# A change to a kernel

A Trainium2 kernel in raw Bass. Each change is traced through the code before it is run; then its result is given, and at the end why.

## The inputs

From the reference program:

~~~python
kernel_name = 'mk_seq_preln_d2_jaxref_r8_099da6'
~~~

The reference program's inputs, by name, type and shape:

~~~text
L0_attn_u: float32 [1, 2048, 128]
L0_attn_W_in: float32 [1064, 128]
L0_attn_conv_w: float32 [288, 1, 4]
L0_attn_conv_b: float32 [288]
L0_attn_dt_bias: float32 [8]
L0_attn_A_log: float32 [8]
L0_attn_D_param: float32 [8]
L0_attn_ln_gamma: float32 [256]
L0_attn_ln_beta: float32 [256]
L0_attn_W_gate: float32 [256, 256]
L0_attn_b_gate: float32 [256]
L0_attn_W_out: float32 [128, 512]
L0_ffn_ln1_w: float32 [128]
L0_ffn_ln1_b: float32 [128]
L0_ffn_ln2_w: float32 [128]
L0_ffn_ln2_b: float32 [128]
L0_ffn_Wqkv: float32 [128, 384]
L0_ffn_bqkv: float32 [384]
L0_ffn_Wo: float32 [128, 128]
L0_ffn_bo: float32 [128]
L0_ffn_gate_W: float32 [128, 8]
L0_ffn_fc1_w: float32 [8, 512, 128]
L0_ffn_fc1_b: float32 [8, 512]
L0_ffn_fc2_w: float32 [8, 128, 512]
L0_ffn_fc2_b: float32 [8, 128]
L1_attn_in_proj_w: float32 [128, 512]
L1_attn_in_proj_b: float32 [512]
L1_attn_conv_w: float32 [256, 1, 4]
L1_attn_conv_b: float32 [256]
L1_attn_x_proj_w: float32 [256, 288]
L1_attn_x_proj_b: float32 [288]
L1_attn_dt_proj_w: float32 [16, 256]
L1_attn_dt_proj_b: float32 [256]
L1_attn_D: float32 [256]
L1_attn_out_proj_w: float32 [256, 128]
L1_attn_out_proj_b: float32 [128]
L1_ffn_w1_w: float32 [512, 128]
L1_ffn_w1_s: float32 [512]
L1_ffn_w2_w: float32 [512, 128]
L1_ffn_w2_s: float32 [512]
L1_ffn_h1_w: float32 [512, 512]
L1_ffn_h1_s: float32 [512]
L1_ffn_h2_w: float32 [512, 512]
L1_ffn_h2_s: float32 [512]
L1_ffn_w3_w: float32 [128, 512]
L1_ffn_w3_s: float32 [128]
~~~

## The kernel

This version passes the check below. Parts that the changes do not touch are left out, as marked.

~~~python
from contextlib import ExitStack
import concourse.bass as bass
from concourse import mybir
F32 = mybir.dt.float32
F32R = mybir.dt.float32r
BF16 = mybir.dt.bfloat16
ALU = mybir.AluOpType
ACT = mybir.ActivationFunctionType
AX = mybir.AxisListType
P = 128
T = 2048
D = 128
BLK = 512
NB = T // BLK
# ... lines 15 to 32 left out
XA, XB, BREP, CREP, DTREP, Z0A, Z0B, X0A, X0B = range(9)
PJ_ORDER = (BREP, CREP, DTREP, Z0A, Z0B, X0A, X0B, XA, XB)
PJ_ACT = (BREP, CREP, DTREP, Z0A, Z0B)
# ... lines 36 to 57 left out
class Fillings:
    def __init__(self, banks, names, emptied):
        self.banks, self.names, self.emptied = banks, names, emptied
        self.at = {name: n for n, name in enumerate(names)}
# ... lines 62 to 68 left out
def build(nc, a):
# ... lines 70 to 76 left out
    def sb(name, shape, dt, at=None):
        size = 4 if dt in (F32, F32R) else 2
        for s in shape[1:]:
            size *= s
        size = (size + 31) // 32 * 32
        if at is None:
            at = free[0]
            free[0] += size
        t = nc.alloc_sbuf_tensor_at(name, shape, dt, offset=at + BASE)
        t_end[name] = at + size
        return t
    t_end = {}
    BASE = (nc.sbuf_base + 31) // 32 * 32
    with ctx:
# ... lines 91 to 97 left out
        one = sb("one", [P, 1], F32)
# ... lines 99 to 101 left out
        ln_mv = sb("ln_mv", [P, TPB, 2], F32)
        ln_ve = sb("ln_ve", [P, 2, TPB], F32)
        ln_rs = sb("ln_rs", [P, 2, TPB], F32)
        xn = sb("xn", [P, TPB, D], F32)
        xT = [sb("xT_hi", [D, BLK], F32R), sb("xT_lo", [D, BLK], F32R)]
        SHARED = free[0]
        inner = sb("inner", [P, NT, D], F32)
        I_END = free[0]
        VW = HA * (HDA + 1)
        KZ_BYTES, QA_BYTES, V_BYTES = HA * BLK * 2, HA // 2 * BLK * 2, (NT * VW + 32) * 4
        KZ = [[I_END + (NB * half + b) * KZ_BYTES // 2 for b in range(NB)] for half in range(2)]
        QA = [I_END + NB * KZ_BYTES + b * QA_BYTES for b in range(NB)]
        V_AT = QA[0] + NB * QA_BYTES
        P_AT = V_AT + V_BYTES
        free[0] = KZ[0][0]
        cacc = sb("cacc", [P, 2, BLK], F32)
        wk = sb("wk", [P, CONV, DI], F32)
        assert free[0] <= KZ[0][1]
        free[0] = KZ[0][1]
        xs_even = sb("xs_even", [P, 4, BLK], F32)
        assert free[0] <= KZ[0][2]
        free[0] = KZ[0][2]
        edec = sb("edec", [P, 2, H0, P], F32)
        mdec = sb("mdec", [P, 2, H0, P], F32)
        assert free[0] <= KZ[1][0]
        free[0] = KZ[1][0]
        convin = sb("convin", [P, 2, CONV - 1 + BLK], F32)
        free[0] = max(free[0], KZ[1][1])
        dt, cs, ecs, bdec = ([sb(f"{n}_even", [P, BLK], F32)] for n in ("dt", "cs", "ecs", "bdec"))
        free[0] = max(free[0], KZ[1][2])
        cs_bc = sb("cs_bc", [P, CS_SLOTS, H0, P], F32)
        xdt = sb("xdt", [P, 2, H0, HD0], F32)
        stmp = sb("stmp", [P, DI], F32)
        dt_tok = sb("dt_tok", [P, 2, H0], F32)
        ncs_tok = sb("ncs_tok", [P, 2, H0], F32)
        yst = sb("yst", [P, TPB, 6], F32)
        ymv = sb("ymv", [P, TPB, 2], F32)
        assert free[0] <= QA[0]
        free[0] = QA[0]
        w_raw = sb("w_raw", [P, 9 * P], F32)
        x0T = sb("x0T", [D, CONV - 1 + BLK], F32)
        dtA = sb("dtA", [P, BLK], F32)
        y_fm_even = sb("y_fm_even", [P, 2, BLK], F32)
        cdec = [sb("cdec_even", [P, BLK], F32)]
        eb = sb("eb", [P, BLK], F32)
        skip = sb("skip", [P, 3, 2, BLK], F32)
        state = sb("state", [P, 2, DI], F32)
        bd_tok = sb("bd_tok", [P, 2, P], F32)
        assert free[0] <= V_AT, (free[0], V_AT)
        free[0] = P_AT
        wg_raw = sb("wg_raw", [P, 8, P], F32)
        dte = sb("dte", [P, BLK], F32)
        sz = sb("sz", [P, 2, BLK], F32)
        yn = sb("yn", [P, TPB, DI], F32)
        yg = sb("yg", [P, 2, BLK], F32)
        sg = sb("sg", [P, 2, BLK], F32)
        y2 = sb("y2", [P, 2, BLK], F32)
        tap_bc = sb("tap_bc", [P, CONV, DI], F32, at=t_end["y2"] - 4096)
        P_END = P_AT + 2 * 4 * 2 * BLK * 4
        assert free[0] <= P_END
        free[0] = P_END
        qk_parts = sb("qk_parts", [P, 2, 3, BLK], BF16)
        blank = sb("blank", [P, 2, BLK], BF16)
        free[0] = max(free[0], A_NEED)
        A_END = free[0]
        wqkv_raw = sb("wqkv_raw", [P, 3, P], F32)
        nx = sb("nx", [P, BLK], F32)
        pl_st = sb("pl_st", [P, TPB, 6], F32)
        pl_mv = sb("pl_mv", [P, TPB, 2], F32)
        pl_ve = sb("pl_ve", [P, 2, TPB], F32)
        pl_rs = sb("pl_rs", [P, 2, TPB], F32)
        wo = sb("wo", [P, D], F32)
        bv = sb("bv", [P, D], F32)
        bo = sb("bo", [P, D], F32)
        W_END = A_END + 6144
        assert free[0] <= W_END
        free[0] = W_END
        xs = [xs_even, sb("xs_odd", [P, 4, BLK], F32)]
        y_fm = [y_fm_even, sb("y_fm_odd", [P, 2, BLK], F32)]
        for bufs, n in ((dt, "dt"), (cs, "cs"), (ecs, "ecs"), (cdec, "cdec"), (bdec, "bdec")):
# ... lines 182 to 187 stand in the diff
        qa = sb("qa", [P, NB, HA // 2, BLK], BF16)
        v9 = sb("v9", [P, NT * VW + 32], F32)
        probs = sb("probs", [P, 2, 4, 2, BLK], F32)
        assert free[0] <= A_END, (free[0], A_END)
        assert free[0] == P_END
        free[0] = W_END + 11776
        mx = sb("mx", [P, 16, 4], F32)
        mneg = sb("mneg", [P, 2, 16], F32)
        mparts = sb("mparts", [P, 2, TPB, 2, 4], BF16)
        mrow = sb("mrow", [8, 2, BLK], BF16)
        o_sb = sb("o_sb", [P, BLK], F32)
        rden = sb("rden", [P, 2, TPB, 4, 1], F32)
        o_tok = sb("o_tok", [P, TPB, D], F32)
        o_fm = sb("o_fm", [P, BLK], F32)
        assert free[0] <= t_end["bdec_odd"], (free[0], t_end["bdec_odd"])
        free[0] = I_END
        nx2 = [sb("nx2_hi", [P, T], F32R), sb("nx2_lo", [P, T], F32R)]
        ew_raw, ew_hi, ew_lo = ([sb(f"ew_{part}0", [P, n, P], dt_)] for part, n, dt_ in
                                (("raw", 2 * FC, F32), ("hi", FC, F32R), ("lo", FC, F32R)))
        MOE_SB_AT = free[0]
        nx2f = sb("nx2f", [P, BLK], F32)
        above = sb("above", [P, TPB, NE, NE], F32)
        equal = sb("equal", [P, TPB, NE, NE], F32)
        moe_sb = sb("moe_sb", [P, 2, BLK], F32, at=MOE_SB_AT)
        assert t_end["moe_sb"] <= free[0]
        gates = sb("gates", [P, TPB, NE], F32)
        gw = sb("gw", [P, NE], F32)
        lower8 = sb("lower8", [P, NE, NE], F32)
        lg = sb("lg", [P, TPB, NE], F32)
        rank = sb("rank", [P, TPB, NE], F32)
        lgm = sb("lgm", [P, TPB, 1], F32)
        ex8 = sb("ex8", [P, TPB, NE], F32)
        b2 = sb("b2", [NE, D], F32)
        gate_bc = [sb("gate_bc0", [P, BLK], F32)]
        KZ_HALF = I_END + HA // 2 * T * 2
        assert free[0] <= KZ_HALF, (free[0], KZ_HALF)
        free[0] = KZ_HALF
        def expert_slot(slot):
            ew_raw.append(sb(f"ew_raw{slot}", [P, 2 * FC, P], F32))
            ew_hi.append(sb(f"ew_hi{slot}", [P, FC, P], F32R))
            ew_lo.append(sb(f"ew_lo{slot}", [P, FC, P], F32R))
        expert_slot(1)
        FRONT_AT = free[0]
        gT = sb("gT", [NE, T], F32, at=t_end["kz"])
        MOE_HIGH = 127232
        free[0] = MOE_HIGH
        hid = sb("hid", [P, HID_SLOTS, FC, BLK], F32)
        expert_slot(2)
        expert_slot(3)
        assert free[0] >= t_end["probs"]
        gate_bc += [sb(f"gate_bc{n}", [P, BLK], F32) for n in range(1, G_SLOTS)]
        assert free[0] <= A_END, (free[0], A_END)
        free[0] = W_END
        sw = sb("sw", [P, 14, P], F32)
        out1_b = sb("out1_b", [P, D], F32)
        sz1 = [sb("sz1_even", [P, 2, BLK], F32)]
        assert BASE + free[0] <= nc.sbuf_usable_end
        free[0] = SHARED
        N_FFN = 2 * HC + 2 * HC * HC + HC
        fw_raw = sb("fw_raw", [P, 2, 4, P], F32)
        fw = [sb("fw_hi", [P, N_FFN, P], F32R), sb("fw_lo", [P, N_FFN, P], F32R)]
        SCAN_AT = free[0]
        cin1 = sb("cin1", [P, 2, CONV - 1 + BLK], F32)
        sz1.append(sb("sz1_odd", [P, 2, BLK], F32))
        u1 = sb("u1", [P, 2, 2, BLK], F32)
        x1T = sb("x1T", [D, BLK], F32)
        xc = sb("xc", [P, 2, BLK], F32)
        dB = sb("dB", [P, BLK], F32)
        delta = sb("delta", [P, 2, 2, BLK], F32)
        du = sb("du", [P, 2, 2, BLK], F32)
        ln_nb = sb("ln_nb", [P, TPB], F32)
        assert SCAN_AT >= FRONT_AT and free[0] <= MOE_HIGH, (SCAN_AT, FRONT_AT, free[0], MOE_HIGH)
        b_bc = sb("b_bc", [P, B_SLOTS, B_ROWS, BLK], F32)
        drive = sb("drive", [P, DRIVE_SLOTS, 2, BLK], F32)
        hst = sb("hst", [P, HBUF, 2, BLK], F32)
        hlast = sb("hlast", [P, NS1, 2], F32)
        assert free[0] <= W_END, (free[0], W_END)
        free[0] = SCAN_AT
        fa = sb("fa", [P, 2, BLK], F32)
        fh = sb("fh", [P, HC, BLK], F32)
        fhs = [sb("fh_hi", [P, 3, HC, BLK], F32R), sb("fh_lo", [P, 3, HC, BLK], F32R)]
        fo = sb("fo", [P, 2, BLK], F32)
        assert free[0] <= W_END, (free[0], W_END)
        psum = ctx.enter_context(nc.psum_tensor("psum", [P, 8, BLK], F32))
        bank = [psum[:, i, :] for i in range(8)]
        s_pair = [psum[:, 0:2, :], psum[:, 2:4, :]]
        S = {n: sem(n) for n in """
            ln_var ln_rstd ln_turned ln_xn pj_act pj_dve xT_lo yn_done yg_done sg_done end_act x_mixed xT_hi
            pj_filled dec_done tok_dve turned m_done xs_ready e_done e_causal y_done state_done
            s_filled yt_filled yb_filled gate_filled out_filled conv_hist dt_done
            sz_ready cs_done eb_done conv_done y2_done y_var y_rstd cs_saved nx_ready parts_rest
            parts_mid qk_evac qk_filled v_done v_filled parts_done inner_ready q_saved k_saved v_ones blank_ready blank_saved in_rest
            bo_added mx_read mrow_done on_done back_copied att_done mx_filled mneg_done mrow_filled p_done
            s_scores pv_done o_copied tok_filled back_filled att_filled rden_done gate_in0 nx2_split lg_done
            gT_done gelu_done moe_added nx2_ready lg_filled gates_done gT_filled lgm_done ex8_done ew_split
            gate_in1 hid_filled slot_in2 down_done hid_gated slot_in3 ew_split_hi gate_in2 moe_copied
            moe_turned moe_pool_consts in_moe c_in_read c_u_read c_db_read c_dt_read b_saved c_mixed
            c_in_filled c_tap c_db_filled c_u_filled c_dt_filled xc_ready y1_ready
            decay_done drive_done delta_ready scanned summed hlast_done c_out_filled x1_done
            in_sw f_a_done f_prod f_g_hi f_o_done f_added fw_split f_filled f_split f_turned f_hi fw_hi in_x
            in_win in_taps wk_ready in_wg in_wo stored pool_order consts act_order a_ready dve_order consts_r
            """.split()}
        def C(name, j=0, w=1):
            return cols[:, COL[name] + j:COL[name] + j + w]
        def ln_stats_dve(o, dve, u, src, double=False, wait=True):
            for i in range(TPB):
                o.did(dve.bn_stats(ln_st[:, i, :], src[:, i, :]))
            o.wait()
            for i in range(TPB):
                o.did(dve.bn_aggr(ln_mv[:, i, :], ln_st[:, i, :]))
            o.wait()
            if double:
                o.did(dve.tensor_scalar(ln_ve[:, 1, :], ln_mv[:, :, 1], 1.0 + EPS, EPS * EPS, ALU.mult, ALU.add))
            dve.tensor_scalar(ln_ve[:, 0, :], ln_mv[:, :, 1], EPS, None, ALU.add).then_inc(S["ln_var"], 1)
            if wait:
                dve.wait_ge(S["ln_rstd"], u + 1)
        def ln_apply_dve(dve, u, src, dst, which):
            if u >= 1:
                dve.wait_ge(S["ln_turned"], u)
            for i in range(TPB):
                ins = dve.tensor_scalar(dst[:, i, :], src[:, i, :], ln_mv[:, i, 0:1], ln_rs[:, which, i:i + 1],
                                        ALU.subtract, ALU.mult)
            ins.then_inc(S["ln_xn"], 1)
        def ln_pool(pool, u, double=False):
            pool.wait_ge(S["ln_var"], u + 1)
            w = 2 if double else 1
            pool.tensor_tensor(ln_rs[:, 0:w, :], ln_ve[:, 0:w, :], mhalf[:, 0:TPB * w].rearrange("p (w i) -> p w i", w=w),
                               ALU.pow).then_inc(S["ln_rstd"], 1)
        def ln_pe(pe, u, out):
            pe.wait_ge(S["ln_xn"], u + 1)
            for i in range(TPB):
                ins = pe.transpose(out[:, i * P:(i + 1) * P], xn[:, i, :], ident[:, :])
            ins.then_inc(S["ln_turned"], 1)
        def mm3(pe, out, w, x, start=True, stop=True):
            pe.matmul(out, w[1], x[0], start=start, stop=False, skip_group_check=True)
            pe.matmul(out, w[0], x[1], start=False, stop=False, skip_group_check=True)
            return pe.matmul(out, w[0], x[0], start=False, stop=stop, skip_group_check=True)
        G = NB * TPB
        def mixer_parts(g):
            b, c = divmod(g, TPB)
            parts = [("end", b - 2, 4), ("front", b, 4)] if c == 0 else [("end", b - 2, 5)] if c == 1 else []
            parts += [("front", b + 1, c), ("end", b - 1, c)]
            return [(what, at, n) for what, at, n in parts if 0 <= at < NB and not (what == "front" and at == 0)] \
                + prep_parts(g)
        def prep_parts(g):
            b, n = divmod(g - 10, TPB)
            return [("prep", b, n)] if 0 <= b < NB // 2 else []
        G_END = G + TPB + 2
        def norm_ahead(g):
            b, c = divmod(g + 1, TPB)
# ... lines 338 to 345 stand in the diff
                    ("prep", 2): [("pq", b, 0), ("pk", b, 0)], ("prep", 3): [("pv", b, 0)]}.get((what, n), [])
        def mixer_emptied(kind, b, j):
            if kind == "pj":
                return (S["pj_act"], 5 * b + PJ_ACT.index(j) + 1) if j in PJ_ACT else (S["xs_ready"], 4 * b + j + 3) if j <= XB \
                    else (S["pj_dve"], 2 * b + j - 6)
            return {"x": (S["xT_hi"], b + 1), "yt": (S["yn_done"], 2 * b + j + 1), "yb": (S["yg_done"], 2 * b + j + 1),
                    "gate": (S["sg_done"], 2 * b + j + 1), "out": (S["end_act"], b + 1),
                    "mix": (S["x_mixed"], b + 1), "px": (S["nx_ready"], b + 1), "pq": (S["qk_evac"], 2 * b + 1),
                    "pk": (S["qk_evac"], 2 * b + 2), "pv": (S["v_done"], b + 1)}[kind]
        ring = Fillings(bank[0:3] + bank[5:7], [name for n in range(5) for name in mixer_fills("front", 0, n)] +
                        [name for g in range(G_END) for part in mixer_parts(g) for name in mixer_fills(*part)], mixer_emptied)
        def front_pe(pe, b, part):
            if part == 0:
                ln_pe(pe, b, ring.take(pe, "x", b, 0))
            if part in (1, 2):
# ... lines 361 to 367 stand in the diff
                if b == 0:
                    pe.wait_ge(S["wk_ready"], CONV)
                for j in PJ_ORDER[7:9]:
                    out = ring.take(pe, "pj", b, j)
                    for k in range(CONV):
                        ins = pe.matmul(out[:, :], wk[:, k, j * P:(j + 1) * P], x0T[:, k:k + BLK], start=(k == 0), stop=(k == CONV - 1))
                    ins.then_inc(S["pj_filled"], 1)
        turn_a, turn_b = bank[3], bank[4]
        ys_bank = bank[7]
        def chunk_front_pe(pe, g):
            b, c = divmod(g, TPB)
            cc = slice(c * P, (c + 1) * P)
            pe.wait_ge(S["dec_done"], b + 1)
            if g >= 1:
                pe.wait_ge(S["tok_dve"], 4 * g - 1)
            pe.transpose(turn_a[:, 0:P], dt[b % 2][:, cc], ident[:, :])
            pe.transpose(turn_a[:, P:2 * P], cs[b % 2][:, cc], ident[:, :])
            pe.transpose(turn_a[:, 2 * P:3 * P], bdec[b % 2][:, cc], ident[:, :]).then_inc(S["turned"], 1)
            if g >= 1:
                pe.wait_ge(S["m_done"], 2 * g)
            pe.wait_ge(S["xs_ready"], 4 * b + 4)
            pe.transpose(turn_b[:, 0:P], xs[b % 2][:, 0, cc], ident[:, :])
            pe.transpose(turn_b[:, P:2 * P], xs[b % 2][:, 1, cc], ident[:, :])
            pe.matmul(turn_b[:, 2 * P:3 * P], xs[b % 2][0:NS0, 2, cc], xs[b % 2][0:NS0, 3, cc], start=True, stop=True).then_inc(S["turned"], 1)
        def chunk_back_pe(pe, g):
            b, c = divmod(g, TPB)
            cc = slice(c * P, (c + 1) * P)
            if g >= 1:
                pe.wait_ge(S["y_done"], g)
            for half in range(2):
                pe.wait_ge(S["m_done"], 2 * g + half + 1)
                for q in range(4):
                    h = 4 * half + q
                    pe.matmul(ys_bank[q * HD0:(q + 1) * HD0, half * P:(half + 1) * P], xdt[:, g % 2, h, :],
                              mdec[:, g % 2, h, :], start=(half == 0), stop=False, skip_group_check=True)
            pe.wait_ge(S["state_done"], g + 1)
            for half in range(2):
                ins = pe.matmul(ys_bank[:, half * P:(half + 1) * P], state[:, g % 2, half * P:(half + 1) * P],
                                cdec[b % 2][:, cc], start=False, stop=True, skip_group_check=True)
            pe.matmul(ys_bank[:, 2 * P:4 * P], bd_tok[:, g % 2, :], xdt[:, g % 2, :, :].rearrange("p h d -> p (h d)"),
                      start=True, stop=True).then_inc(S["s_filled"], 1)
        def end_pe(pe, b, part):
            if part == 0:
                pe.wait_ge(S["y_done"], TPB * (b + 1))
                for pair in range(2):
                    out = ring.take(pe, "yt", b, pair)
                    for i in range(2):
                        for half in range(2):
                            ins = pe.transpose(out[:, (2 * i + half) * P:(2 * i + half + 1) * P],
                                               y_fm[b % 2][:, half, (2 * pair + i) * P:(2 * pair + i + 1) * P], ident[:, :])
                    ins.then_inc(S["yt_filled"], 1)
            elif part == TURN_Y[b]:
                pe.wait_ge(S["yn_done"], 2 * b + 2)
                for half in range(2):
                    out = ring.take(pe, "yb", b, half)
                    for i in range(TPB):
                        ins = pe.transpose(out[:, i * P:(i + 1) * P], yn[:, i, half * P:(half + 1) * P], ident[:, :])
                    ins.then_inc(S["yb_filled"], 1)
            elif part == 3:
                pe.wait_ge(S["yg_done"], 2 * b + 2)
                if b == 0:
                    pe.wait_ge(S["in_wg"], 16)
                for m in range(2):
                    out = ring.take(pe, "gate", b, m)
                    for k in range(2):
                        ins = pe.matmul(out[:, :], wg_raw[:, 2 * k + m, :], yg[:, k, :], start=(k == 0), stop=(k == 1))
                    ins.then_inc(S["gate_filled"], 1)
            elif part == 4:
                pe.wait_ge(S["pj_dve"], 2 * b + 2)
                pe.wait_ge(S["y2_done"], b + 1)
                out = ring.take(pe, "out", b, 0)
                for k in range(4):
                    src = skip[:, b % 3, k, :] if k < 2 else y2[:, k - 2, :]
                    ins = pe.matmul(out[:, :], wg_raw[:, 4 + k, :], src, start=(k == 0), stop=(k == 3))
                ins.then_inc(S["out_filled"], 1)
            elif part == 5:
                out = ring.take(pe, "mix", b, 0)
                pe.wait_ge(S["end_act"], b + 1)
                for i in range(TPB):
                    ins = pe.transpose(out[:, i * P:(i + 1) * P], dte[:, i * P:(i + 1) * P], ident[:, :])
                ins.then_inc(S["out_filled"], 1)
        def front_act(o, act, b, part):
            def pj(j):
                act.wait_ge(S["pj_filled"], 9 * b + PJ_ORDER.index(j) + 1)
                return ring.bank("pj", b, j)[:, :]
            if part == 0:
                act.wait_ge(S["ln_turned"], b + 1)
                if b == 0:
                    act.wait_ge(S["consts"], 1)
                    act.activation(x0T[:, 0:CONV - 1], one[:, 0:1].broadcast_to([P, CONV - 1]), ACT.Copy, scale=0.0)
                else:
                    act.wait_ge(S["pj_filled"], 9 * b)
                    act.wait_ge(S["xT_hi"], b)
                    o.did(act.activation(x0T[:, 0:CONV - 1], x0T[:, BLK:], ACT.Copy))
                    o.wait()
                act.activation(x0T[:, CONV - 1:], ring.bank("x", b, 0)[:, :], ACT.Copy).then_inc(S["xT_hi"], 1)
            elif part == 1:
# ... lines 465 to 480 stand in the diff
                if b >= 1:
                    act.wait_ge(S["dec_done"], b)
                act.activation(ecs[b % 2][:, :], cs[b % 2][:, :], ACT.Exp)
                for c in range(TPB):
# ... lines 485 to 495 stand in the diff
            sp.wait_ge(S["cs_done"], b + 1)
            sp.dma_start(cs_rows[b].rearrange("c h t -> h c t"), cs[b % 2][0:P:NS0, :].rearrange("h (c t) -> h c t", c=TPB)).then_inc(S["cs_saved"], 16)
        def cs_load_sp(sp, g):
            b, c = divmod(g, TPB)
            sp.wait_ge(S["cs_saved"], 16 * (b + 1))
            if g >= CS_SLOTS:
                sp.wait_ge(S["e_done"], 2 * (g - CS_SLOTS + 1))
            sp.dma_start(cs_bc[:, g % CS_SLOTS, :, :], cs_rows[b, c].partition_broadcast(P)
                         ).then_inc(cs_in[g % CS_SLOTS], 16)
        def mixer_sp(sp):
            for g in range(G):
                if g % TPB == 0:
                    cs_save_sp(sp, g // TPB)
                if g == CS_SLOTS:
                    blank_save_sp(sp)
                cs_load_sp(sp, g)
        def chunk_act(act, g):
            s = g % 2
            act.wait_ge(cs_in[g % CS_SLOTS], 16 * (g // CS_SLOTS + 1))
            act.wait_ge(S["tok_dve"], 4 * g + 2)
            if g >= 2:
                act.wait_ge(S["m_done"], 2 * (g - 1))
            for h in range(H0):
                ins = act.activation(edec[:, s, h, :], cs_bc[:, g % CS_SLOTS, h, :], ACT.Exp, bias=ncs_tok[:, s, h:h + 1])
                if h % 4 == 3:
                    ins.then_inc(S["e_done"], 1)
        def chunk_pool(pool, g):
            for half in range(2):
                pool.wait_ge(S["e_done"], 2 * g + half + 1)
                tile = edec[:, g % 2, 4 * half:4 * half + 4, :]
                pool.affine_select(out=tile, in_=tile, compare_op=ALU.is_ge, fill=0.0, base=0,
                                   pattern=[[0, 4], [1, P]], channel_multiplier=-1).then_inc(S["e_causal"], 1)
        def end_act(act, b, part):
            if part == TURN_Y[b]:
                if b >= 1:
                    act.wait_ge(S["y2_done"], b)
                for half in range(2):
                    act.wait_ge(S["yb_filled"], 2 * b + half + 1)
                    act.activation(yg[:, half, :], ring.bank("yb", b, half)[:, :], ACT.Identity,
                                   scale=C("gamma", half), bias=C("beta", half)).then_inc(S["yg_done"], 1)
            elif part == 3:
                if b == 0:
                    act.wait_ge(S["in_wg"], 16)
                    act.activation(wg_raw[:, 6:8, :], wg_raw[:, 6:8, :], ACT.Copy, scale=0.5)
                for m in range(2):
                    act.wait_ge(S["gate_filled"], 2 * b + m + 1)
                    act.activation(sg[:, m, :], ring.bank("gate", b, m)[:, :], ACT.Tanh, scale=0.5,
                                   bias=half_gate[:, m:m + 1]).then_inc(S["sg_done"], 1)
            elif part == 4:
                if b >= 1:
                    act.wait_ge(S["out_filled"], 2 * b)
                act.wait_ge(S["out_filled"], 2 * b + 1)
                act.activation(dte[:, :], ring.bank("out", b, 0)[:, :], ACT.Copy).then_inc(S["end_act"], 1)
        def lo_part(dve, out, value, hi):
            return dve.tensor_tensor(out, value, hi.bitcast(F32), ALU.subtract)
        conv0_at = {}
        def conv0_dve(o, dve, b, taps):
            for k in taps:
                for j in range(2):
                    w = C("conv0_w", CONV * (BREP + j) + k)
                    if k == 0:
                        dve.wait_ge(S["pj_act"], 5 * b + j + 1)
                        conv0_at[j] = o.did(dve.tensor_scalar(cacc[:, j, :], convin[:, j, 0:BLK], w, None, ALU.mult))
                        continue
                    o.wait(conv0_at[j])
                    ins = dve.scalar_tensor_tensor(cacc[:, j, :], convin[:, j, k:k + BLK], w, cacc[:, j, :], ALU.mult, ALU.add)
                    if k < CONV - 1:
                        conv0_at[j] = o.did(ins)
                    else:
                        ins.then_inc(S["conv_done"], 1)
        def front_early_dve(o, dve, b, part):
            if part == 0 and b <= 1:
                if b == 1:
                    dve.wait_ge(S["in_rest"], 16)
                src = x_tok[:, b * TPB:(b + 1) * TPB, :]
# ... lines 571 to 581 stand in the diff
                if b >= 2:
                    dve.wait_ge(S["cs_saved"], 16 * (b - 1))
                for c in range(TPB):
                    cc = slice(c * P, (c + 1) * P)
# ... lines 586 to 592 stand in the diff
                    dve.memset(convin[:, :, 0:CONV - 1], 0.0).then_inc(S["conv_hist"], 1)
                else:
                    dve.tensor_copy(convin[:, :, 0:CONV - 1], convin[:, :, BLK:BLK + CONV - 1]).then_inc(S["conv_hist"], 1)
            elif part == 2:
                if b >= 3:
                    dve.wait_ge(S["out_filled"], 2 * (b - 3) + 1)
                for n in range(2):
# ... lines 600 to 605 stand in the diff
                    ln_pool(pool, b)
            elif part == 3:
                if b >= 2:
                    pool.wait_ge(S["state_done"], TPB * (b - 1) + 1)
                pool.wait_ge(S["xs_ready"], 4 * b + 2)
                pool.wait_ge(S["eb_done"], b + 1)
                o.did(pool.tensor_tensor(bdec[b % 2][:, :], xs[b % 2][:, 2, :], eb[:, :], ALU.mult))
                pool.tensor_tensor(cdec[b % 2][:, :], xs[b % 2][:, 3, :], ecs[b % 2][:, :], ALU.mult).then_inc(S["dec_done"], 1)
        def end_pool(o, pool, b, part):
            if part == 1:
                pool.wait_ge(S["y_var"], b + 1)
                pool.tensor_tensor(ln_rs[:, 0, :], ln_ve[:, 0, :], mhalf[:, 0:TPB], ALU.pow).then_inc(S["y_rstd"], 1)
        def chunk_front_dve(dve, g):
            s = g % 2
            dve.wait_ge(S["turned"], 2 * g + 1)
            if g >= 2:
                dve.wait_ge(S["s_filled"], g - 1)
            dve.tensor_copy(dt_tok[:, s, :], turn_a[:, 0:P:NS0]).then_inc(S["tok_dve"], 1)
            dve.tensor_scalar(ncs_tok[:, s, :], turn_a[:, P:2 * P:NS0], -1.0, None, ALU.mult).then_inc(S["tok_dve"], 1)
            dve.tensor_copy(bd_tok[:, s, :], turn_a[:, 2 * P:3 * P]).then_inc(S["tok_dve"], 1)
            dve.wait_ge(S["turned"], 2 * g + 2)
            dve.wait_ge(S["tok_dve"], 4 * g + 1)
            dve.tensor_tensor(xdt[:, s, :, :], turn_b[:, 0:2 * P].rearrange("p (h d) -> p h d", h=H0),
                              dt_tok[:, s, :].unsqueeze(2).broadcast_to([P, H0, HD0]), ALU.mult).then_inc(S["tok_dve"], 1)
        def chunk_mid_dve(dve, g):
            s = g % 2
            for half in range(2):
                hs = slice(4 * half, 4 * half + 4)
                dve.wait_ge(S["e_causal"], 2 * g + half + 1)
                dve.tensor_tensor(mdec[:, s, hs, :], edec[:, s, hs, :],
                                  turn_b[:, 2 * P:3 * P].unsqueeze(1).broadcast_to([P, 4, P]), ALU.mult).then_inc(S["m_done"], 1)
        def chunk_back_dve(o, dve, g):
            b, c = divmod(g, TPB)
            cc = slice(c * P, (c + 1) * P)
            if b >= 2 and c == 0:
                dve.wait_ge(S["yt_filled"], 2 * b - 2)
            dve.wait_ge(S["s_filled"], g + 1)
            for half in range(2):
                ins = dve.scalar_tensor_tensor(y_fm[b % 2][:, half, cc], xs[b % 2][:, half, cc], C("d0", half),
                                               ys_bank[:, half * P:(half + 1) * P], ALU.mult, ALU.add)
            dve.tensor_tensor(stmp[:, :], ys_bank[:, 2 * P:4 * P], headmask[:, :, :].rearrange("p h d -> p (h d)"),
                              ALU.mult).then_inc(S["y_done"], 1)
            dve.wait_ge(S["y_done"], g + 1)
            dve.scalar_tensor_tensor(state[:, (g + 1) % 2, :], state[:, g % 2, :], ecs[b % 2][:, (c + 1) * P - 1:(c + 1) * P],
                                     stmp[:, :], ALU.mult, ALU.add).then_inc(S["state_done"], 1)
        def end_early_dve(o, dve, b, part):
            if part != 1:
                return
            for i in range(TPB):
                dve.wait_ge(S["yt_filled"], 2 * b + i // 2 + 1)
                src = ring.bank("yt", b, i // 2)[:, (i % 2) * DI:(i % 2 + 1) * DI]
                o.did(dve.bn_stats(yst[:, i, :], src))
            o.wait()
            for i in range(TPB):
                o.did(dve.bn_aggr(ymv[:, i, :], yst[:, i, :]))
            o.wait()
            dve.tensor_scalar(ln_ve[:, 0, :], ymv[:, :, 1], EPS, None, ALU.add).then_inc(S["y_var"], 1)
            if b == NB - 1:
                early_dve(o, dve, G)
                end_norm_dve(dve, b)
        def end_norm_dve(dve, b):
            dve.wait_ge(S["y_rstd"], b + 1)
            if b >= 1:
                dve.wait_ge(S["yb_filled"], 2 * b)
            for i in range(TPB):
                src = ring.bank("yt", b, i // 2)[:, (i % 2) * DI:(i % 2 + 1) * DI]
                ins = dve.tensor_scalar(yn[:, i, :], src, ymv[:, i, 0:1], ln_rs[:, 0, i:i + 1], ALU.subtract, ALU.mult)
                if i % 2:
                    ins.then_inc(S["yn_done"], 1)
        def end_late_dve(o, dve, b, part):
            if part == 1 and b < NB - 1:
                end_norm_dve(dve, b)
            if part == 3:
                if b >= 1:
                    dve.wait_ge(S["out_filled"], 2 * (b - 1) + 1)
                for m in range(2):
                    dve.wait_ge(S["sg_done"], 2 * b + m + 1)
                    ins = dve.scalar_tensor_tensor(y2[:, m, :], sg[:, m, :], 1.0, yg[:, m, :], ALU.add, ALU.mult)
                ins.then_inc(S["y2_done"], 1)
            if part == 5:
# ... lines 686 to 714 left out
        def maxima_table():
# ... lines 716 to 724 left out
            for s, (k, kp) in enumerate(STEPS):
# ... lines 726 to 740 left out
        for s, quarters in enumerate(MX_AT):
            for hh, quarter in enumerate(quarters):
# ... lines 743 to 865 left out
        def store_sp(sp, b):
            for n, done in enumerate(("qk_evac", "parts_mid", "parts_done")):
                for j, rows in enumerate((Q_ROWS, K_ROWS)):
# ... lines 869 to 873 left out
        def load_sp(sp, b):
# ... lines 875 to 880 left out
            for half, loaded in enumerate((first_loaded[b % 2], last_loaded)):
# ... lines 882 to 888 left out
        def prep_sp(sp):
            sp.wait_ge(S["blank_saved"], 32)
            sp.wait_ge(S["xs_ready"], 16)
# ... lines 892 to 894 left out
            sp.wait_ge(S["pj_act"], 5 * NB)
# ... lines 896 to 1089 left out
        def probs_act(act, k, kp, hh):
# ... lines 1091 to 1097 left out
            act.activation(probs[:, st % 2, hh, :, lo:], s_pair[n % 2][:, :, lo:], ACT.Exp, scale=SCALE).then_inc(S["p_done"], 1)
# ... lines 1099 to 1141 left out
        def attention_pe(pe):
            for k, (b, grp) in enumerate(ITEMS):
# ... lines 1144 to 1178 left out
        def attention_act(act):
            for k, (b, grp) in enumerate(ITEMS):
# ... lines 1181 to 1250 left out
        first_of = [min(n for n, u in enumerate(UNITS) if u[0] == e) for e in range(NE)]
        last_of = [max(n for n, u in enumerate(UNITS) if u[0] == e) for e in range(NE)]
        block_end = [max(n for n, u in enumerate(UNITS) if u[1] == b) for b in range(NB)]
# ... lines 1254 to 1289 left out
        def route_act(act, kind, b):
# ... lines 1291 to 1297 left out
            elif kind == "ex":
                act.wait_ge(S["lgm_done"], b + 1)
                act.activation(ex8[:, :, :], lg[:, :, :], ACT.Exp).then_inc(S["ex8_done"], 1)
# ... lines 1301 to 1608 left out
        def scan_front_act(o, act, b, part):
# ... lines 1610 to 1622 left out
            elif part == "x":
                if b >= 1:
                    act.wait_ge(S["conv_done"], 2 * NB + 2 * b)
                    act.activation(cin1[:, :, 0:CONV - 1], cin1[:, :, BLK:BLK + CONV - 1], ACT.Copy).then_inc(S["conv_hist"], 1)
                act.wait_ge(S["conv_hist"], NB + b + 1)
# ... lines 1628 to 1644 left out
            elif part == "xc":
                for j in range(2):
# ... lines 1647 to 1649 left out
                    act.activation(xc[:, j, :], scan_bank("cv", b, j)[:, :], ACT.Silu, bias=C("conv1_b", j)).then_inc(S["xc_ready"], 1)
            elif part == "gate":
                act.wait_ge(S["c_in_read"], 4 * b + 4)
                act.activation(sz1[b % 2][:, :, :], sz1[b % 2][:, :, :], ACT.Silu).then_inc(S["sz_ready"], 1)
# ... lines 1654 to 1676 left out
        def scan_front_dve(o, dve, b, part):
            if part == "stats":
# ... lines 1679 to 1685 left out
                if b == 0:
                    dve.memset(cin1[:, :, 0:CONV - 1], 0.0).then_inc(S["conv_hist"], 1)
# ... lines 1688 to 1715 left out
        def state_act(act, b, n):
# ... lines 1717 to 1721 left out
            act.activation(decay[k % 2], delta[:, b % 2, :, :], ACT.Exp, scale=-float(n + 1)).then_inc(S["decay_done"], 1)
# ... lines 1723 to 1892 left out
        def net_pe(pe):
# ... lines 1894 to 1896 left out
            for b in range(NB):
# ... lines 1898 to 1903 left out
                for l, (name, w0) in enumerate((("h1", W_H1), ("h2", W_H2))):
# ... lines 1905 to 1924 left out
        def net_act(act):
            act.wait_ge(S["c_mixed"], NB)
            net_hi_act(act, 0)
            for b in range(NB):
                for m in range(HC):
# ... lines 1930 to 1932 left out
                    act.activation(fa[:, m % 2, :], net_fill.bank("w1", b, m)[:, :], ACT.Silu,
# ... lines 1934 to 1937 left out
                for l, scale in enumerate(("h1_s", "h2_s")):
# ... lines 1939 to 2025 left out
        def _(pool):
# ... lines 2027 to 2031 left out
            o.did(pool.memset(one[:, :], 1.0))
# ... lines 2033 to 2060 left out
            for g in range(G_END):
# ... lines 2062 to 2065 left out
                for what, b, n in sorted(mixer_parts(g), key=lambda part: part[2] != 0):
                    if what == "front":
# ... lines 2068 to 2082 left out
        def _(act):
# ... lines 2084 to 2086 left out
            act.activation(a_neg[:, :], C("a_log"), ACT.Exp).then_inc(S["a_ready"], 1)
            for n in range(5):
                front_act(o, act, 0, n)
            for g in range(G_END):
                if g < G:
                    chunk_act(act, g)
                for what, b, n in mixer_parts(g):
                    if what == "front":
# ... lines 2095 to 2107 left out
        def _(dve):
# ... lines 2109 to 2116 left out
            for n in range(5):
                front_early_dve(o, dve, 0, n)
                front_late_dve(o, dve, 0, n)
            for g in range(G_END):
                if g < G:
                    chunk_front_dve(dve, g)
                for what, b, n in mixer_parts(g):
                    if what == "front":
# ... lines 2125 to 2136 left out
                for what, b, n in mixer_parts(g):
                    if what == "front":
                        front_late_dve(o, dve, b, n)
# ... lines 2140 to 2155 left out
        def _(pe):
# ... lines 2157 to 2160 left out
            for g in range(G_END):
# ... lines 2162 to 2165 left out
                for what, b, n in mixer_parts(g):
                    if what == "front":
# ... lines 2168 to 2251 left out
~~~

## The check

Each version is built for the chip and then run in the instruction-level simulator with its race detector on. The run must end, and the outputs must be finite and agree with the reference within bounds. A version can fail by a data race, a semaphore race, a deadlock, NaN or inf, wrong values, a read of memory that it has not written, or a refusal by the build. The simulator fills memory that was never written with NaN and refuses most reads of bytes that still belong to an earlier tile. The race detector takes semaphore waits and drains, with what follows from them, as order. Queue order serves between TensorE's matmuls and transposes, except in the row-tile case below; on another engine it does not order a compute instruction's write after an earlier compute instruction's read, whatever the distance. It also counts as data races, when nothing orders them, two engines on one PSUM bank and 32-partition quadrant, reads included; two matmuls from different row tiles of one tiling mode into one bank and quadrant; and two Pool instructions in which different Q7 cores both read or both write the same 16 partitions, the cores being counted from each operand's start partition. A wait on an engine's compute instruction covers its earlier compute instructions. Most reads of SBUF or PSUM bytes last written under another tensor's name are refused, padding included.

## Change 1, to the kernel above

~~~diff
--- before.py
+++ after.py
@@ -182,6 +182,7 @@
             bufs.append(sb(f"{n}_odd", [P, BLK], F32))
         qk_f = sb("qk_f", [P, 2, BLK], F32)
         qk_r = sb("qk_r", [P, 2, BLK], F32)
+        table_ahead = sb("table_ahead", [P, 3 * NB], F32)
         assert BASE + free[0] <= nc.sbuf_usable_end
         free[0] = I_END
         kz = sb("kz", [P, 2, NB, 2, HA // 4, BLK], BF16)
@@ -338,8 +339,8 @@
             return [b + 1] if c == 0 and 2 <= b + 1 < NB else []
         TURN_Y = [2] * (NB - 1) + [1]
         def mixer_fills(what, b, n):
-            return {("front", 0): [("x", b, 0)], ("front", 1): [("pj", b, j) for j in PJ_ORDER[0:2]],
-                    ("front", 2): [("pj", b, j) for j in PJ_ORDER[2:7]], ("front", 3): [("pj", b, j) for j in PJ_ORDER[7:9]],
+            return {("front", 0): [("x", b, 0)], ("front", 1): [("pj", b, j) for j in PJ_ORDER[0:3]],
+                    ("front", 2): [("pj", b, j) for j in PJ_ORDER[3:7]], ("front", 3): [("pj", b, j) for j in PJ_ORDER[7:9]],
                     ("end", 0): [("yt", b, 0), ("yt", b, 1)], ("end", TURN_Y[b]): [("yb", b, 0), ("yb", b, 1)],
                     ("end", 3): [("gate", b, 0), ("gate", b, 1)], ("end", 4): [("out", b, 0)],
                     ("end", 5): [("mix", b, 0)], ("prep", 1): [("px", b, 0)],
@@ -361,7 +362,7 @@
                 pe.wait_ge(S["xT_hi"], b + 1)
                 if b == 0:
                     pe.wait_ge(S["in_win"], 16)
-                for j in PJ_ORDER[0:2] if part == 1 else PJ_ORDER[2:7]:
+                for j in PJ_ORDER[0:3] if part == 1 else PJ_ORDER[3:7]:
                     out = ring.take(pe, "pj", b, j)
                     pe.matmul(out[:, :], w_raw[:, j * P:(j + 1) * P], x0T[:, CONV - 1:], start=True, stop=True).then_inc(S["pj_filled"], 1)
             if part == 3:
@@ -465,16 +466,11 @@
                 act.wait_ge(S["conv_hist"], b + 1)
                 for j in (BREP, CREP):
                     act.activation(convin[:, j - BREP, CONV - 1:], pj(j), ACT.Copy).then_inc(S["pj_act"], 1)
-            elif part == 2:
                 if b >= 2:
                     act.wait_ge(S["dt_done"], b - 1)
                     act.wait_ge(S["turned"], 2 * TPB * (b - 1))
                 act.activation(dt[b % 2][:, :], pj(DTREP), ACT.Softplus, bias=C("dt_bias")).then_inc(S["pj_act"], 1)
-                if b >= 1:
-                    act.wait_ge(S["pj_dve"], 2 * b)
-                for n, j in enumerate((Z0A, Z0B)):
-                    act.activation(sz[:, n, :], pj(j), ACT.Silu).then_inc(S["pj_act"], 1)
-            elif part == 3:
+            elif part == 2:
                 if b >= 2:
                     act.wait_ge(S["state_done"], TPB * (b - 1) + 1)
                 act.wait_ge(S["cs_done"], b + 1)
@@ -485,11 +481,19 @@
                     cc = slice(c * P, (c + 1) * P)
                     ins = act.activation(eb[:, cc], cs[b % 2][:, cc], ACT.Exp, scale=-1.0, bias=cs[b % 2][:, (c + 1) * P - 1:(c + 1) * P])
                 ins.then_inc(S["eb_done"], 1)
+                if b >= 1:
+                    act.wait_ge(S["pj_dve"], 2 * b)
+                for n, j in enumerate((Z0A, Z0B)):
+                    act.activation(sz[:, n, :], pj(j), ACT.Silu).then_inc(S["pj_act"], 1)
+            elif part == 3:
                 for n, j in enumerate((BREP, CREP)):
                     act.wait_ge(S["conv_done"], 2 * b + n + 1)
                     act.activation(xs[b % 2][:, j, :], cacc[:, n, :], ACT.Silu, bias=C("conv0_b", j)).then_inc(S["xs_ready"], 1)
                 for j in (XA, XB):
                     act.activation(xs[b % 2][:, j, :], pj(j), ACT.Silu, bias=C("conv0_b", j)).then_inc(S["xs_ready"], 1)
+            if part in (1, 2, 3):
+                at = 3 * b + part - 1
+                act.activation(table_ahead[:, at:at + 1], one[:, 0:1], ACT.Exp)
         cs_rows = nc.dram_tensor("cs_rows", (NB, TPB, H0, P), F32, kind="Internal").ap()
         cs_in = [sem(f"cs_in{n}") for n in range(CS_SLOTS)]
         def cs_save_sp(sp, b):
@@ -571,11 +575,6 @@
                 ln_stats_dve(o, dve, b, src)
                 ln_apply_dve(dve, b, src, xn, 0)
             elif part == 2:
-                dve.wait_ge(S["conv_hist"], b + 1)
-                if b >= 1:
-                    dve.wait_ge(S["xs_ready"], 4 * b)
-                conv0_dve(o, dve, b, (0, 1))
-            elif part == 3:
                 dve.wait_ge(S["pj_act"], 5 * b + 3)
                 dve.tensor_scalar(dtA[:, :], dt[b % 2][:, :], a_neg[:, 0:1], None, ALU.mult).then_inc(S["dt_done"], 1)
                 dve.wait_ge(S["dt_done"], b + 1)
@@ -586,7 +585,12 @@
                     ins = dve.tensor_tensor_scan(cs[b % 2][:, cc], one[:, 0:1].broadcast_to([P, P]), dtA[:, cc], 0.0,
                                                  ALU.mult, ALU.add)
                 ins.then_inc(S["cs_done"], 1)
-                conv0_dve(o, dve, b, (2, 3))
+                dve.wait_ge(S["conv_hist"], b + 1)
+                if b >= 1:
+                    dve.wait_ge(S["xs_ready"], 4 * b)
+                conv0_dve(o, dve, b, (0, 1))
+            elif part == 3:
+                conv0_dve(o, dve, b, (3,))
         def front_late_dve(o, dve, b, part):
             if part == 0:
                 if b == 0:
@@ -600,6 +604,7 @@
                     dve.wait_ge(S["pj_filled"], 9 * b + PJ_ORDER.index(X0A) + n + 1)
                     dve.wait_ge(S["pj_act"], 5 * b + 4 + n)
                     dve.tensor_tensor(skip[:, b % 3, n, :], ring.bank("pj", b, X0A + n)[:, :], sz[:, n, :], ALU.mult).then_inc(S["pj_dve"], 1)
+                conv0_dve(o, dve, b, (2,))
         def front_pool(o, pool, b, part):
             if part == 0:
                 if b <= 1:
~~~

### Trace

1. The diff, hunk by hunk.
 - `table_ahead`: new SBUF tile [P, 12] F32, 48 bytes padded to 64, after `qk_r`.
 - `mixer_fills`: DTREP's fill moves from front part 2 to part 1.
 - `front_pe`: the matching matmul moves the same way (`w_raw`, `x0T`, `pj_filled`).
 - `front_act`: Softplus into `dt` joins part 1; `ecs`/`eb` become part 2, followed by the two `sz` Silus; part 3 keeps the four `xs` Silus. Parts 1 to 3 each end with an Exp into one `table_ahead` column.
 - `front_early_dve`: `dtA` and the `cs` scan move to part 2, then taps 0 and 1; part 3 has tap 3 only.
 - `front_late_dve`: tap 2 after the `skip` products in part 2.

2. `table_ahead`. Index `3 * b + part - 1` runs from 0 (b=0, part 1) through 5 (b=1, part 3) to 11 (b=3, part 3), inside 12 columns. Nothing reads the tile, so no stale value can escape. Its input `one[:, 0:1]` is written by Pool; ACT passes `act.wait_ge(S["consts"], 1)` in part 0 of block 0 and already reads `one` there. An fp32 SBUF-to-SBUF Exp on ACT is legal. The tile starts at W_END + 30720 (8192 + 4096 + 10240 + 4096 + 4096). The later `W_END + 11776` group is bounded by `t_end["bdec_odd"]`, so it does not reach it. The absolute total needs omitted sizes and cannot be formed; growth is 64 bytes.

3. Ring order. Does the list still match the takes? With g = 4B + c, the steady sequence is out, x, yt0, yt1 | mix, B, C, D | Z0A, Z0B, X0A, X0B, yb0, yb1 | XA, XB, gate0, gate1. Between C and D there was only end(B-1, 1), which has no fill while `TURN_Y` is 2, and prep at g=9 does not exist. The global order and the banks are therefore unchanged. `PJ_ORDER[0:3]` and `[3:7]` agree in fills and PE. `pj_filled` is still 9b+3 for D. ACT still increments `pj_act` as B, C, D, Z0A, Z0B, matching `PJ_ACT`.

4. Does D, taken one iteration earlier, wait for something too late? D reuses the bank five fills back, yt0 of block B-1, emptied at `yn_done >= 2b+1`. That comes from `end_norm_dve` in `end_late_dve` part 1, at the same c=1. PE iteration c=1 now waits for DVE's late work of c=1; previously D was taken at c=2. `end_norm_dve` waits `y_rstd` (Pool, from `y_var` in DVE's early part) and `yb_filled` 2b (an older block). yt was filled at c=0. The mix fill that DVE part 5 may need is issued before D. No cycle in those.

5. What remains is chunk work between DVE's early and late loops. `chunk_mid_dve(g)` needs `e_causal`, from `chunk_act(g)` and Pool. `chunk_act(g)` precedes ACT's parts and needs `tok_dve` 4g+2, from turns that PE makes. `chunk_back_dve` needs `s_filled`. If PE issued that chunk's back after the take of D while DVE needed it before its late loop, a deadlock would follow. The calls are in omitted lines. `end_pe` part 0 waits `y_done` TPB·(b+1) at g = 4(b+1), so PE issues chunk 4b+3's back before the parts of that iteration. Backs g-1 before the parts on both engines close the loop without a cycle; the printed lines show none, and this stays the open point.

6. ACT part 1, `dt`. For b=2, `dt_done >= 1` and `turned >= 8` cover DVE's and PE's reads of `dt[0]` from block 0. At front(2,1), g=5, eight turns come from chunks 0 to 3, already issued. For b=3 it is 2 and 16, with g=9. Closed by the waits that moved with the write.

7. ACT part 2. For b=2, `state_done >= 5` is asked at g=6: chunk 3's back, two iterations back. For b=3, 9 at g=10. `cs_done >= b+1` comes from DVE early part 2 of the same iteration, whose input `pj_act >= 5b+3` was met by ACT part 1. `dec_done >= b` is from block b-1. DVE's late `skip` then waits `pj_act` 5b+4+n, after ACT's Silus; ACT needs only DVE's early work for them. In block 0: ACT part 1, DVE early 2, ACT part 2, DVE late 2, no loop. yb1 on PE reuses Z0A's bank, again freed by ACT part 2 with no need of yb1.

8. Part 3 lost its `state_done` wait ahead of the `xs` writes. Is `xs[b % 2]` still protected? ACT passed that wait in part 2, earlier in its own stream, and `dec_done >= b` too, so the b-2 readers have completed. `sz` is still behind `pj_dve >= 2b`.

9. DVE `cs` and `dtA`, one part earlier. The b-2 readers of `cs[b % 2]`: ACT's part 2 of b-2 precedes the ACT part 1 that sets 5b+3; the SP read is covered by `cs_saved >= 16*(b-1)`; PE's turns by ACT's `turned` wait before the Softplus. The prior scan's read of `dtA` is covered because ACT waited `cs_done >= b` before that same 5b+3.

10. Taps. Tap 0 has `conv_hist`, `xs_ready >= 4b` and `pj_act` 5b+j+1. The Trainium skill's VectorE page says the DRAIN does not make a same-engine read after write safe, so each link needs a wait: taps 1, 2 and 3 each do `o.wait(conv0_at[j])`, and taps 0 to 2 record with `o.did`. The sequence is 0,1 (early 2), 2 (late 2), 3 (early 3), all once; `conv_done` still comes only from tap 3, twice per block.

11. History. DVE's copy into the `convin` head follows taps 0 to 2, which read the head; tap 3 waited for tap 2 and itself reads columns 3 onward, outside the head. ACT's next body write waits `conv_hist`, whose increment covers tap 3.

12. Downstream, `prep_sp` waits for `xs_ready` 16 and `pj_act` 20; the last Z0B now completes later, which only strengthens the second.

13. Weighing: the data orders close by printed waits. The riskiest new access is D's fill over yt0's bank; `ring.take` on `yn_done` orders it, leaving a same-iteration wait whose freedom from a cycle rests on where omitted lines put the chunk backs. A deadlock there is the leading alternative, then a space refusal. The forecast is a pass.

Verdict before the run: it passes the check (chance of passing: 75 in 100).

### Result

The version passed the check. It also gave the right result on a Trainium2 chip.

## Why change 1 passed

A near version deadlocked:

~~~text
DeadlockException: Deadlock detected!
simulate(): machine quiescent with 18 timeline(s) still parked — deadlock:
  Core 0: DVE waits for ACT, ACT waits for PE, PE waits for DVE.
  Core 0: DVE is stuck at I-3791 (TensorScalarPtr, kernel.py:585): pj_act (Se
~~~

From that version to this one:

~~~diff
--- before.py
+++ after.py
@@ -576,10 +576,4 @@
                 ln_apply_dve(dve, b, src, xn, 0)
             elif part == 2:
-                dve.wait_ge(S["conv_hist"], b + 1)
-                if b >= 1:
-                    dve.wait_ge(S["xs_ready"], 4 * b)
-                conv0_dve(o, dve, b, (0, 1))
-        def front_late_dve(o, dve, b, part):
-            if part == 1:
                 dve.wait_ge(S["pj_act"], 5 * b + 3)
                 dve.tensor_scalar(dtA[:, :], dt[b % 2][:, :], a_neg[:, 0:1], None, ALU.mult).then_inc(S["dt_done"], 1)
@@ -592,5 +586,12 @@
                                                  ALU.mult, ALU.add)
                 ins.then_inc(S["cs_done"], 1)
-            elif part == 0:
+                dve.wait_ge(S["conv_hist"], b + 1)
+                if b >= 1:
+                    dve.wait_ge(S["xs_ready"], 4 * b)
+                conv0_dve(o, dve, b, (0, 1))
+            elif part == 3:
+                conv0_dve(o, dve, b, (3,))
+        def front_late_dve(o, dve, b, part):
+            if part == 0:
                 if b == 0:
                     dve.memset(convin[:, :, 0:CONV - 1], 0.0).then_inc(S["conv_hist"], 1)
@@ -604,5 +605,5 @@
                     dve.wait_ge(S["pj_act"], 5 * b + 4 + n)
                     dve.tensor_tensor(skip[:, b % 3, n, :], ring.bank("pj", b, X0A + n)[:, :], sz[:, n, :], ALU.mult).then_inc(S["pj_dve"], 1)
-                conv0_dve(o, dve, b, (2, 3))
+                conv0_dve(o, dve, b, (2,))
         def front_pool(o, pool, b, part):
             if part == 0:
~~~

The tight place is DTREP's earlier fill. In the full sequence out, x, yt0, yt1, mix, BREP, CREP, DTREP over five banks, which the code reaches at front(3, 1), DTREP takes yt0's bank, so PE waits for `yn_done`. `end_norm_dve` gives it, in DVE's late loop of the same iteration.

That is safe only if DVE does not need DTREP before that point. Here `dve.wait_ge(S["pj_act"], 5 * b + 3)` stands in `front_early_dve` part 2, one iteration later. DVE can finish `end_norm_dve`, PE fills DTREP, and ACT runs the Softplus.

The near version had that wait in `front_late_dve` part 1. `mixer_parts` lists front before end, so the wait came ahead of `end_norm_dve`. DVE waited for the Softplus, ACT for `pj_filled`, PE for `yn_done`. The message gives the same ring, and its stuck TensorScalarPtr on `pj_act` is likely the `dtA` instruction. The dispatch of `end_late_dve` is left out, but the cycle fits it. The front(b, 1) trips with a yt fill before them are b = 2 and 3. At b = 2 there is no mix fill yet, so DTREP takes the bank of x, which ACT empties at `xT_hi`; the trip that hung is therefore likely b = 3, where DTREP takes yt0's bank.

The rule comes from the code and the message: a wait must not precede, on its own engine, the work that its producer needs. The chip result is this version's alone; the near version on a chip is not run.

The trace in hindsight. The forecast was right. Step 4 decided it: it found DTREP over yt0's bank, emptied by `end_norm_dve` in the same iteration. The steady sequence of steps 3 and 4 puts DTREP over yt0's bank only at front(3, 1); at front(2, 1) the mix fill is absent and DTREP follows x. The gap is that steps 4 and 5 never name where DVE first waits for DTREP, `dve.wait_ge(S["pj_act"], 5 * b + 3)` in early part 2, which is what opens the ring. Step 7 only notes that wait as met by ACT part 1, and step 13 lays the freedom from a cycle on the chunk backs alone. Step 5 rested on left-out lines about the chunk backs; the pass settles that doubt, and the space doubt of step 13.

To carry over. When a fill moves earlier in a shared PSUM ring, find what empties the bank it reuses, and check that the emptying engine does not wait for that fill's result before its emptying work in its own stream.
